# A change to a kernel

A Trainium2 kernel in Tile for eight cores. Each change is traced through the code before it is run; then its result is given, and at the end why.

## The inputs

From the reference program:

~~~python
kernel_name = 'mk_prb_d1_jaxref_r4_bb15a5'
~~~

The reference program's inputs, by name, type and shape, before any split over the cores:

~~~text
L0_attn_x: bfloat16 [2, 2048, 256]
L0_attn_w_down_q: bfloat16 [128, 256]
L0_attn_w_down_kv: bfloat16 [128, 256]
L0_attn_w_up_q: bfloat16 [1024, 128]
L0_attn_w_up_k: bfloat16 [1024, 128]
L0_attn_w_up_v: bfloat16 [1024, 128]
L0_attn_w_out: bfloat16 [256, 1024]
L0_attn_ln_scale: bfloat16 [256]
L0_attn_ln_bias: bfloat16 [256]
L0_ffn_router_w: bfloat16 [256, 16]
L0_ffn_w_gate_up: bfloat16 [16, 256, 512]
L0_ffn_w_down: bfloat16 [16, 256, 256]
~~~

## The kernel

This version passes the check below.

~~~python
import numpy as np
import concourse.bass as bass
from concourse import mybir
F32 = mybir.dt.float32
F16 = mybir.dt.float16
BF16 = mybir.dt.bfloat16
AF = mybir.ActivationFunctionType
ALU = mybir.AluOpType
AX = mybir.AxisListType
EPS = 1e-5
U32 = mybir.dt.uint32
I32 = mybir.dt.int32
def input_shard_spec():
    return {
        "L0_attn_x": ("core_a", ("core_b", "hbm"), None),
        "L0_attn_w_up_q": (("core_b", "hbm"), None),
        "L0_attn_w_up_k": (("core_b", "hbm"), None),
        "L0_attn_w_up_v": (("core_b", "hbm"), None),
    }
def _rope_tables():
    inv = (1.0 / 10000.0 ** (np.arange(0, 64, 2, dtype=np.float32) / 64)).astype(np.float32)
    t = np.arange(2048, dtype=np.float32)
    fr = np.outer(t, inv)
    cos = np.concatenate([np.cos(fr), np.cos(fr)], -1)[:, ::2]
    sin = np.concatenate([np.sin(fr), np.sin(fr)], -1)[:, ::2]
    idx = (np.arange(128) % 64) // 2
    return cos[:, idx].T.astype(np.float16), sin[:, idx].T.astype(np.float16)
def kernel(tc, ins, outs):
    nc = tc.nc
    x, out = ins["L0_attn_x"], outs[0]
    cos_np, sin_np = _rope_tables()
    cos_d = nc.inline_tensor(np.ascontiguousarray(cos_np), name="rope_cos")
    sin_d = nc.inline_tensor(np.ascontiguousarray(sin_np), name="rope_sin")
    id_d = nc.inline_tensor(np.eye(128, dtype=np.float16), name="ident16")
    tri = np.triu(np.ones((16, 16))).T.reshape(-1)
    rc_np = np.concatenate(
        [np.arange(16), 64 * np.arange(8), tri, np.arange(128), np.repeat(np.arange(32), 16)]
    ).astype(np.float16)
    rc_d = nc.inline_tensor(np.tile(rc_np, (128, 1)), name="route_const")
    up_d = nc.inline_tensor(np.triu(np.ones((128, 128)), 1).astype(np.float16), name="upper16")
    tok_d = nc.inline_tensor(
        (np.arange(128)[:, None] + 128 * np.arange(4)[None, :]).astype(np.float32), name="tok_ids"
    )
    xnd = nc.dram_tensor("xn_scratch", [512, 256], F16)
    ys = nc.dram_tensor("ys_scratch", [2048, 256], F16)
    pid_pe = nc.tensor.partition_id()
    a_pe = nc.tensor.snap((pid_pe // 4) * 4)
    from contextlib import ExitStack
    with ExitStack() as es:
        cp = es.enter_context(tc.sbuf_pool(name="const", bufs=1))
        wp = es.enter_context(tc.sbuf_pool(name="work", bufs=2))
        pb = es.enter_context(tc.sbuf_pool(name="pt", bufs=4))
        ps = es.enter_context(tc.psum_pool(name="ps", bufs=1))
        def psB(shape=(128, 512), dt=F32):
            return ps.tile(list(shape), dt, name="psR", tag="R", bufs=6)
        po = [ps.tile([128, 2, 2, 65], F32, name=f"psO{r}") for r in range(2)]
        def warm(n):
            t = psB()
            for _ in range(n):
                nc.tensor.matmul(t[:], wrm[:, 0:128], wrm[:], start=True, stop=True)
        ms = ExitStack()
        ms.enter_context(tc.manual_schedule(engines=None))
        wrm = cp.tile([128, 512], F16, name="wrm")
        nc.vector.memset(wrm[:], 0.0)
        dm = cp.tile([128, 2], F32, name="dm")
        nc.gpsimd.memset(dm[:], 1.0)
        nc.scalar.activation(dm[:, 0:1], dm[:, 1:2], AF.Sqrt)
        xo = cp.tile([128, 4, 256], BF16, name="xo")
        xov = x[0].rearrange("(g p) d -> p g d", p=128)
        for b in range(2):
            nc.sync.dma_start(out=xo[:, 2 * b : 2 * b + 2, :], in_=xov[:, 2 * b : 2 * b + 2, :])
        id16 = cp.tile([128, 128], F16, name="id16")
        nc.sync.dma_start(out=id16[:], in_=id_d[:, :])
        lnr = cp.tile([4, 128], BF16, name="lnr")
        nc.sync.dma_start(out=lnr[0:2, :], in_=ins["L0_attn_ln_scale"][:].rearrange("(h p) -> h p", p=128))
        nc.sync.dma_start(out=lnr[2:4, :], in_=ins["L0_attn_ln_bias"][:].rearrange("(h p) -> h p", p=128))
        wdn = cp.tile([128, 2, 256], BF16, name="wdn")
        nc.sync.dma_start(out=wdn[:, 1, :], in_=ins["L0_attn_w_down_kv"][:, :])
        nc.sync.dma_start(out=wdn[:, 0, :], in_=ins["L0_attn_w_down_q"][:, :])
        wup = cp.tile([128, 3, 2, 128], BF16, name="wup")
        for i, n in ((1, "k"), (0, "q"), (2, "v")):
            nc.sync.dma_start(
                out=wup[:, i, :, :], in_=ins[f"L0_attn_w_up_{n}"][:, :].rearrange("(a p) c -> p a c", p=128)
            )
        rw = cp.tile([128, 2, 16], BF16, name="rw")
        nc.scalar.dma_start(out=rw[:], in_=ins["L0_ffn_router_w"][:, :].rearrange("(k p) e -> p k e", p=128))
        rc = cp.tile([128, 920], F16, name="rc")
        nc.scalar.dma_start(out=rc[:], in_=rc_d[:, :])
        upper = cp.tile([128, 128], F16, name="upper")
        nc.scalar.dma_start(out=upper[:], in_=up_d[:, :])
        tok = cp.tile([128, 4], F32, name="tok")
        nc.scalar.dma_start(out=tok[:], in_=tok_d[:, :])
        cosT = cp.tile([128, 2048], F16, name="cosT")
        sinT = cp.tile([128, 2048], F16, name="sinT")
        nc.sync.dma_start(out=cosT[:], in_=cos_d[:, :])
        nc.sync.dma_start(out=sinT[:], in_=sin_d[:, :])
        wout = wp.tile([128, 2, 1024], BF16, name="wout", tag="wgu", bufs=4)
        nc.sync.dma_start(out=wout[:], in_=ins["L0_attn_w_out"][:, :].rearrange("(k p) e -> p k e", p=128))
        ones = cp.tile([128, 128], F16, name="ones")
        nc.gpsimd.memset(ones[:], 1.0)
        one = cp.tile([128, 128], F16, name="one")
        nc.gpsimd.memset(one[:], 0.0)
        nc.gpsimd.memset(one[0:1, :], 1.0)
        nc.gpsimd.memset(one[64:65, :], 1.0)
        NBQ = 4
        bq = [cp.tile([128, 256], F16, name=f"bq{i}") for i in range(NBQ)]
        for i in range(NBQ):
            nc.gpsimd.memset(bq[i][:], 0.0)
        va = cp.tile([128, 16, 4, 65], F16, name="va")
        nc.gpsimd.memset(va[:, :, :, 64:65], 1.0)
        warm(9)
        qg = [cp.tile([128, 128], F16, name="cq0"), cp.tile([128, 3, 128], F16, name="cq1")]
        ckv = cp.tile([128, 512], F16, name="ckv")
        cRk = cp.tile([128, 8, 512], F16, name="cRk")
        cRq0 = cp.tile([128, 8, 128], F16, name="cRq0")
        cRq1 = cp.tile([128, 8, 3, 128], F16, name="cRq1")
        ots = [cp.tile([128, 8, 2, 128], F16, name=f"ot{g}") for g in range(4)]
        recvs = [cp.tile([128, 8, 256], F16, name=f"recv{g}") for g in range(4)]
        fins = [cp.tile([128, 256], BF16, name=f"fin{g}") for g in range(4)]
        evs = [cp.tile([128, 8, 256], BF16, name=f"every{g}") for g in range(4)]
        cc = es.enter_context(
            tc.collective(replica_groups=[list(range(8))], shared_outs=[t[:] for t in [cRk, cRq0, cRq1] + recvs + evs], sems=11)
        )
        st = cp.tile([128, 4, 6], F32, name="st")
        mv = cp.tile([128, 4, 2], F32, name="mv")
        idb = cp.tile([128, 128], BF16, name="idb")
        for t in range(4):
            nc.vector.bn_stats(st[:, t, :], xo[:, t, :])
            if t == 1:
                nc.vector.tensor_copy(idb[:], id16[:])
        for t in range(4):
            nc.vector.bn_aggr(mv[:, t, :], st[:, t, :])
        rs = cp.tile([128, 2, 4], F32, name="rs")
        nc.vector.tensor_scalar(rs[:, 0, :], mv[:, :, 1], 1.0 + EPS, EPS * EPS, op0=ALU.mult, op1=ALU.add)
        nc.vector.tensor_scalar(rs[:, 1, :], mv[:, :, 1], EPS, None, op0=ALU.add)
        nc.scalar.activation(rs[:], rs[:], AF.Sqrt)
        plr = psB([128, 4], BF16)
        nc.tensor.transpose(plr[:], lnr[:], idb[0:4, 0:4])
        lnf = cp.tile([128, 4], F32, name="lnf")
        nc.vector.tensor_copy(lnf[:], plr[:])
        lnb = cp.tile([128, 2], BF16, name="lnb")
        nc.vector.tensor_copy(lnb[:], plr[:, 2:4])
        nc.vector.reciprocal(rs[:], rs[:])
        wds = cp.tile([128, 2, 2, 128], F16, name="wds")
        wdu = cp.tile([128, 2, 2, 128], BF16, name="wdu")
        cbias = cp.tile([128, 2], F32, name="cbias")
        for i in (1, 0):
            pw = psB([128, 2, 128], BF16)
            for h in range(2):
                nc.tensor.transpose(pw[:, h, :], wdn[:, i, h * 128 : h * 128 + 128], idb[:])
            nc.scalar.copy(wdu[:, i], pw[:])
        xh = cp.tile([128, 4, 256], F16, name="xh")
        base = cp.tile([128, 4, 256], F32, name="base")
        xn16 = cp.tile([128, 4, 256], F16, name="xn16")
        for t in range(4):
            nc.vector.tensor_scalar(
                xh[:, t, :], xo[:, t, :], mv[:, t, 0:1], rs[:, 0, t : t + 1], op0=ALU.subtract, op1=ALU.mult
            )
        pcs = {}
        for i in (1, 0):
            pcs[i] = psB([128, 1], F32)
            for h in range(2):
                nc.tensor.matmul(pcs[i][:], wdu[:, i, h, :], lnb[:, h : h + 1], start=h == 0, stop=h == 1)
        warm(2)
        xhT = [cp.tile([128, 512], F16, name=f"xhT{h}") for h in range(2)]
        for h in range(2):
            nc.vector.tensor_scalar(wds[:, 1, h, :], wdu[:, 1, h, :], lnf[:, h : h + 1], None, op0=ALU.mult)
        for h in range(2):
            pt = psB([128, 512], F16)
            for t in range(4):
                nc.tensor.transpose(pt[:, t * 128 : t * 128 + 128], xh[:, t, h * 128 : h * 128 + 128], id16[:])
            if h == 0:
                nc.scalar.copy(xhT[0][:], pt[:])
            else:
                nc.vector.tensor_copy(xhT[1][:], pt[:])
        for i in (1, 0):
            nc.vector.tensor_copy(cbias[:, i : i + 1], pcs[i][:])
        for h in range(2):
            nc.vector.tensor_scalar(wds[:, 0, h, :], wdu[:, 0, h, :], lnf[:, h : h + 1], None, op0=ALU.mult)
        pc = psB()
        for h in range(2):
            nc.tensor.matmul(pc[:], wds[:, 1, h, :], xhT[h][:], start=h == 0, stop=h == 1)
        nc.scalar.activation(ckv[:], pc[:], AF.Identity, bias=cbias[:, 1:2])
        cc.remote_dma_broadcast_einops(cRk[:], ckv[:], remote_sem=cc.sems[8], repeat="R p f -> S p R f")
        cc.wait_inc(cc.sems[8], 16, acquire=[cRk[:]])
        pc = psB()
        for h in range(2):
            nc.tensor.matmul(pc[:], wds[:, 0, h, :], xhT[h][:], start=h == 0, stop=h == 1)
        nc.scalar.activation(qg[0][:], pc[:, 0:128], AF.Identity, bias=cbias[:, 0:1])
        cc.remote_dma_broadcast_einops(cRq0[:], qg[0][:], remote_sem=cc.sems[9], repeat="R p f -> S p R f")
        cc.wait_inc(cc.sems[9], 16, acquire=[cRq0[:]])
        nc.scalar.activation(
            qg[1][:], pc[:, 128:512].rearrange("p (g f) -> p g f", g=3), AF.Identity, bias=cbias[:, 0:1]
        )
        cc.remote_dma_broadcast_einops(
            cRq1[:].rearrange("p r g f -> p r (g f)"),
            qg[1][:].rearrange("p g f -> p (g f)"),
            remote_sem=cc.sems[10],
            repeat="R p f -> S p R f",
        )
        cc.wait_inc(cc.sems[10], 16, acquire=[cRq1[:]])
        for t in range(4):
            nc.vector.tensor_scalar(
                xn16[:, t, :], xo[:, t, :], mv[:, t, 0:1], rs[:, 1, t : t + 1], op0=ALU.subtract, op1=ALU.mult
            )
        nc.sync.dma_start(out=xnd[:, :].rearrange("(g p) d -> p g d", p=128), in_=xn16[:])
        def base_init(t):
            nc.gpsimd.tensor_scalar(
                base[:, t, :], xo[:, t, :], mv[:, t, 0:1], rs[:, 1, t : t + 1], op0=ALU.subtract, op1=ALU.mult
            )
            nc.gpsimd.tensor_tensor(base[:, t, :], base[:, t, :], xo[:, t, :], op=ALU.add)
        wuT = cp.tile([128, 2, 2, 256], F16, name="wuT")
        wvT = cp.tile([128, 256], F16, name="wvT")
        for i in (1, 0, 2):
            pw = psB([128, 2, 128], BF16)
            for h in range(2):
                nc.tensor.transpose(pw[:, h, :], wup[:, i, h, :], idb[:])
            pwf = pw[:].rearrange("p a b -> p (a b)")
            if i == 2:
                nc.scalar.copy(wvT[:], pwf)
            else:
                sc = 0.125 if i == 0 else 1.0
                nc.scalar.activation(wuT[:, i, 0, :], pwf, AF.Copy, scale=sc)
                src = wuT[:, i, 0, :].rearrange("p (i two) -> p i two", two=2)
                dst = wuT[:, i, 1, :].rearrange("p (i two) -> p i two", two=2)
                nc.vector.tensor_scalar(dst[:, :, 0:1], src[:, :, 1:2], -1.0, None, op0=ALU.mult)
                nc.vector.tensor_copy(dst[:, :, 1:2], src[:, :, 0:1])
        qT = [cp.tile([128, 4, 4, 128], F16, name=f"qT{j}") for j in range(2)]
        kT = [cp.tile([128, 2048], F16, name=f"kT{j}") for j in range(2)]
        woT = cp.tile([128, 8, 256], BF16, name="woT")
        def rope(i, j, n, mode):
            pr = []
            for r in range(2):
                p_ = psB((128, 4, 128))
                if i == 1:
                    rhs = cRk[:, bass.ds(a_pe + n, 1), :].rearrange("p o f -> p (o f)")
                else:
                    rhs = cRq1[:, bass.ds(a_pe, 4), n - 1, :] if n else cRq0[:, bass.ds(a_pe, 4), :]
                nc.tensor.matmul(p_[:], wuT[:, i, r, j * 128 : j * 128 + 128], rhs, start=True, stop=True)
                pr.append(p_)
            if i == 1:
                dst = kT[j][:, n * 512 : n * 512 + 512].rearrange("p (c f) -> p c f", c=4)
                tabs = [t[:, n * 512 : n * 512 + 512].rearrange("p (c f) -> p c f", c=4) for t in (cosT, sinT)]
            else:
                dst = qT[j][:, n]
                tabs = [
                    t[:].rearrange("p (c g f) -> p g c f", c=4, g=4)[:, n] for t in (cosT, sinT)
                ]
            tt = [wp.tile([128, 4, 128], F16, name=f"t{r}") for r in range(2)]
            ev = [wp.tile([128, 4, 128], F16, name=f"ev{r}") for r in range(2)]
            for r in range(2):
                nc.scalar.copy(ev[r][:], pr[r][:])
            nc.vector.tensor_tensor(tt[0][:], ev[0][:], tabs[0], op=ALU.mult)
            (nc.vector if mode < 2 else nc.gpsimd).tensor_tensor(tt[1][:], ev[1][:], tabs[1], op=ALU.mult)
            (nc.vector if mode == 0 else nc.gpsimd).tensor_tensor(dst, tt[0][:], tt[1][:], op=ALU.add)
        def vproj(t2):
            pv = psB()
            for u in range(2):
                t = t2 * 2 + u
                nc.tensor.matmul(
                    pv[:, u * 256 : u * 256 + 256],
                    cRk[:, bass.ds(a_pe + t // 4, 1), (t % 4) * 128 : (t % 4) * 128 + 128].rearrange(
                        "p o f -> p (o f)"
                    ),
                    wvT[:],
                    start=True,
                    stop=True,
                )
            nc.scalar.copy(va[:, 2 * t2 : 2 * t2 + 2, :, 0:64], pv[:].rearrange("p (u h d) -> p u h d", u=2, h=4))
        def wo_t(t2):
            pw = psB([128, 2, 2, 128], BF16)
            for t in range(2):
                for h in range(2):
                    tt = 2 * t2 + t
                    nc.tensor.transpose(pw[:, t, h, :], wout[:, h, tt * 128 : tt * 128 + 128], idb[:])
            nc.scalar.copy(woT[:, 2 * t2 : 2 * t2 + 2, :], pw[:].rearrange("p t a b -> p t (a b)"))
        xnT = [cp.tile([128, 512], F16, name=f"xnT{h}") for h in range(2)]
        for h in range(2):
            pt = psB([128, 512], F16)
            for g in range(4):
                nc.tensor.transpose(pt[:, g * 128 : g * 128 + 128], xn16[:, g, h * 128 : h * 128 + 128], id16[:])
            if h == 0:
                nc.scalar.copy(xnT[0][:], pt[:])
            else:
                nc.vector.tensor_copy(xnT[1][:], pt[:])
        warm(3)
        lps = psB((128, 4, 16))
        for g in range(4):
            for h in range(2):
                nc.tensor.matmul(
                    lps[:, g, :], xnT[h][:, g * 128 : g * 128 + 128], rw[:, h, :], start=h == 0, stop=h == 1
                )
        lg = cp.tile([128, 4, 16], F32, name="lg")
        nc.vector.tensor_copy(lg[:], lps[:])
        m8 = cp.tile([128, 4, 8], F32, name="m8")
        i8 = cp.tile([128, 4, 8], U32, name="i8")
        for g in range(4):
            nc.vector.max(m8[:, g, :], lg[:, g, :])
        for g in range(4):
            nc.vector.max_index(i8[:, g, :], m8[:, g, :], lg[:, g, :])
        ix = cp.tile([128, 4, 2], F32, name="ix")
        nc.vector.tensor_copy(ix[:], i8[:, :, 0:2])
        mk = [cp.tile([128, 4, 16], F16, name=f"mk{k}") for k in range(2)]
        for k in range(2):
            nc.vector.tensor_tensor(
                mk[k][:],
                rc[:, 0:16].unsqueeze(1).to_broadcast([128, 4, 16]),
                ix[:, :, k].unsqueeze(2).to_broadcast([128, 4, 16]),
                op=ALU.is_equal,
            )
        mm = cp.tile([128, 4, 16], F16, name="mm")
        nc.vector.tensor_tensor(mm[:], mk[0][:], mk[1][:], op=ALU.add)
        pps = psB((128, 5, 16))
        for g in (4, 0, 1, 2, 3):
            for g2 in range(min(g + 1, 4)):
                nc.tensor.matmul(
                    pps[:, g, :],
                    (upper if g2 == g else ones)[:],
                    mm[:, g2, :],
                    start=g2 == 0,
                    stop=g2 == min(g, 3),
                )
        warm(2)
        tb = cp.tile([128, 16, 8], F32, name="tb")
        nc.vector.tensor_tensor(
            tb[:],
            rc[:, 16:24].unsqueeze(1).to_broadcast([128, 16, 8]),
            pps[:, 4, :].unsqueeze(2).to_broadcast([128, 16, 8]),
            op=ALU.is_lt,
        )
        nb = cp.tile([128, 16], F32, name="nb")
        nc.vector.tensor_reduce(nb[:], tb[:], axis=AX.X, op=ALU.add)
        t3 = cp.tile([128, 16, 16], F32, name="t3")
        nc.vector.tensor_tensor(
            t3[:],
            nb[:].unsqueeze(1).to_broadcast([128, 16, 16]),
            rc[:, 24:280].rearrange("p (a b) -> p a b", a=16),
            op=ALU.mult,
        )
        ce = cp.tile([128, 16], F32, name="ce")
        nc.vector.tensor_reduce(ce[:], t3[:], axis=AX.X, op=ALU.add)
        s64 = cp.tile([128, 16], F32, name="s64")
        nc.vector.tensor_tensor(s64[:], ce[:], nb[:], op=ALU.subtract)
        nc.vector.tensor_scalar(s64[:], s64[:], 64.0, None, op0=ALU.mult)
        sl_ = cp.tile([128, 4, 16], F32, name="sl_")
        nc.vector.tensor_tensor(
            sl_[:], pps[:, 0:4, :], s64[:].unsqueeze(1).to_broadcast([128, 4, 16]), op=ALU.add
        )
        rope(1, 0, 0, 0)
        idx = cp.tile([128, 2, 4], I32, name="idx")
        tp = cp.tile([128, 2, 4, 16], F32, name="tp")
        sf = cp.tile([128, 2, 4], F32, name="sf")
        for k in range(2):
            nc.vector.tensor_tensor(tp[:, k], sl_[:], mk[k][:], op=ALU.mult)
        nc.vector.tensor_reduce(sf[:], tp[:], axis=AX.X, op=ALU.add)
        nc.vector.tensor_scalar(idx[:], sf[:], 2047.0, None, op0=ALU.min)
        lohi = cp.tile([128, 2, 2, 4], I32, name="lohi")
        nc.vector.tensor_scalar(lohi[:, 0], idx[:], 127, None, op0=ALU.bitwise_and)
        nc.vector.tensor_scalar(lohi[:, 1], idx[:], 7, None, op0=ALU.logical_shift_right)
        lof = cp.tile([128, 2, 8], F16, name="lof")
        nc.vector.tensor_copy(lof[:], lohi[:].rearrange("p a k g -> p a (k g)"))
        rope(0, 0, 0, 0)
        rope(1, 0, 1, 1)
        rope(1, 0, 2, 1)
        inv = cp.tile([128, 16], I32, name="inv")
        blk = cp.tile([1, 32], I32, name="blk")
        def route_tail():
            LO = cp.tile([128, 8, 128], F16, name="LO")
            nc.vector.tensor_tensor(
                LO[:],
                rc[:, 280:408].unsqueeze(1).to_broadcast([128, 8, 128]),
                lof[:, 0, :].unsqueeze(2).to_broadcast([128, 8, 128]),
                op=ALU.is_equal,
            )
            HI = cp.tile([128, 8, 16], F16, name="HI")
            nc.vector.tensor_tensor(
                HI[:],
                rc[:, 0:16].unsqueeze(1).to_broadcast([128, 8, 16]),
                lof[:, 1, :].unsqueeze(2).to_broadcast([128, 8, 16]),
                op=ALU.is_equal,
            )
            HT = cp.tile([128, 2, 4, 16], F16, name="HT")
            nc.vector.tensor_tensor(
                HT[:],
                HI[:].rearrange("p (k g) e -> p k g e", k=2),
                tok[:].unsqueeze(1).unsqueeze(3).to_broadcast([128, 2, 4, 16]),
                op=ALU.mult,
            )
            pin = psB((128, 16))
            for i in range(8):
                nc.tensor.matmul(
                    pin[:], LO[:, i, :], HT[:].rearrange("p k g e -> p (k g) e")[:, i, :], start=i == 0, stop=i == 7
                )
            nc.vector.tensor_copy(inv[:], pin[:])
            bt = cp.tile([1, 32, 16], F32, name="bt")
            nc.vector.tensor_tensor(
                bt[:],
                ce[0:1, :].unsqueeze(1).to_broadcast([1, 32, 16]),
                rc[0:1, 408:920].rearrange("p (a b) -> p a b", a=32),
                op=ALU.is_le,
            )
            bf = cp.tile([1, 32], F32, name="bf")
            nc.vector.tensor_reduce(bf[:], bt[:], axis=AX.X, op=ALU.add)
            nc.vector.tensor_scalar(blk[:], bf[:], 15.0, None, op0=ALU.min)
        wk = cp.tile([128, 2, 4], F32, name="wk")
        def route_w():
            e2 = cp.tile([128, 4], F32, name="e2")
            nc.vector.tensor_tensor(e2[:], m8[:, :, 1], m8[:, :, 0], op=ALU.subtract)
            nc.scalar.activation(e2[:], e2[:], AF.Exp)
            sm_ = cp.tile([128, 4], F32, name="sm_")
            nc.vector.tensor_scalar(sm_[:], e2[:], 2.0, 2.0, op0=ALU.mult, op1=ALU.add)
            nc.vector.reciprocal(wk[:, 0, :], sm_[:])
            nc.vector.tensor_tensor(wk[:, 1, :], wk[:, 0, :], e2[:], op=ALU.mult)
        ygs = {}
        xsl = {}
        def ffn_g(P):
            xsl[P] = wp.tile([128, 256], F16, name="xsl", bufs=4)
            nc.gpsimd.indirect_dma_start(
                out=xsl[P][:],
                out_offset=None,
                in_=xnd[:, :],
                in_offset=bass.IndirectOffsetOnAxis(ap=inv[:, P : P + 1], axis=0),
            )
        xsT = {}
        gts = {}
        wds_ = {}
        def ffn_t(P):
            pt = psB((128, 2, 128), F16)
            for h in range(2):
                nc.tensor.transpose(pt[:, h, :], xsl[P][:, h * 128 : h * 128 + 128], id16[:])
            xsT[P] = wp.tile([128, 2, 128], F16, name="xsT", bufs=2)
            nc.scalar.copy(xsT[P][:], pt[:])
        def ffn_w(P):
            wgu = wp.tile([128, 2, 2, 512], BF16, name="wgu", tag="wgu", bufs=4)
            wdw = wp.tile([128, 2, 2, 256], BF16, name="wdw", tag="wdw", bufs=4)
            for i in range(2):
                b = 2 * P + i
                e = nc.values_load(
                    blk[0:1, b : b + 1],
                    engines=[mybir.EngineType.SP],
                    min_val=0,
                    max_val=15,
                    skip_runtime_bounds_check_because="a count of 16 flags, clamped to 15",
                )
                nc.sync.dma_start(
                    out=wgu[:, i],
                    in_=ins["L0_ffn_w_gate_up"][bass.ds(e, 1)].rearrange("o (k p) f -> p (o k) f", p=128),
                )
                nc.sync.dma_start(
                    out=wdw[:, i], in_=ins["L0_ffn_w_down"][bass.ds(e, 1)].rearrange("o (k p) f -> p (o k) f", p=128)
                )
            wds_[P] = (wgu, wdw)
        def ffn_gu(P):
            wgu = wds_[P][0]
            pg = psB((128, 4, 128))
            for i in range(2):
                for fb in range(4):
                    for h in range(2):
                        nc.tensor.matmul(
                            pg[:, fb, i * 64 : i * 64 + 64],
                            wgu[:, i, h, fb * 128 : fb * 128 + 128],
                            xsT[P][:, h, i * 64 : i * 64 + 64],
                            start=h == 0,
                            stop=h == 1,
                        )
            th = wp.tile([128, 2, 128], F32, name="th")
            nc.scalar.activation(th[:], pg[:, 0:2, :], AF.Tanh, scale=0.5)
            gu = wp.tile([128, 4, 128], F32, name="gu")
            nc.scalar.copy(gu[:], pg[:])
            v = wp.tile([128, 2, 128], F32, name="v")
            nc.gpsimd.tensor_tensor(v[:], gu[:, 0:2, :], gu[:, 2:4, :], op=ALU.mult)
            nc.gpsimd.tensor_tensor(th[:], th[:], v[:], op=ALU.mult)
            gts[P] = wp.tile([128, 2, 128], F16, name="gt", bufs=3)
            nc.gpsimd.tensor_tensor(gts[P][:], th[:], v[:], op=ALU.add)
        def ffn_d(P):
            py = psB((128, 256))
            for f in range(2):
                for i in range(2):
                    nc.tensor.matmul(
                        py[i * 64 : i * 64 + 64, :],
                        gts[P][:, f, i * 64 : i * 64 + 64],
                        wds_[P][1][:, i, f, :],
                        start=f == 0,
                        stop=f == 1,
                    )
            ysb = wp.tile([128, 256], F16, name="ysb", bufs=3)
            nc.scalar.copy(ysb[:], py[:])
            nc.sync.dma_start(out=ys[P * 128 : P * 128 + 128, :], in_=ysb[:])
        def ffn_td(i):
            if i < 16:
                ffn_t(i)
            if i >= 2:
                ffn_d(i - 2)
        def ffn_g1(P):
            ffn_gu(P)
        def ffn_comb(g):
            if not ygs:
                ygs[0] = wp.tile([128, 2, 4, 256], F16, name="yg", tag="wgu", bufs=4)
            yg = ygs[0]
            for k in range(2):
                nc.gpsimd.indirect_dma_start(
                    out=yg[:, k, g, :],
                    out_offset=None,
                    in_=ys[:, :],
                    in_offset=bass.IndirectOffsetOnAxis(ap=idx[:, k, g : g + 1], axis=0),
                )
            for k in range(2):
                yw = wp.tile([128, 256], F32, name="yw")
                nc.gpsimd.tensor_scalar(yw[:], yg[:, k, g, :], wk[:, k, g : g + 1], None, op0=ALU.mult)
                nc.gpsimd.tensor_tensor(base[:, g, :], base[:, g, :], yw[:], op=ALU.add)
        units = [(g, j, u) for g in range(4) for j in range(2) for u in range(2)]
        mps = {}
        def a_step(w, i):
            g, j, u = units[w]
            qt, n = i // 4, i % 4
            if i == 0:
                mps[w] = wp.tile([128, 2, 2, 4], F32, name="mp")
            pas = [psB(), psB()]
            for h in range(2):
                nc.tensor.matmul(
                    pas[h][:],
                    qT[j][h * 64 : h * 64 + 64, g, 2 * u + qt, :],
                    kT[j][h * 64 : h * 64 + 64, n * 512 : n * 512 + 512],
                    start=True,
                    stop=True,
                )
            for h in range(2):
                nc.vector.tensor_reduce(mps[w][:, h, qt, n : n + 1], pas[h][:], axis=AX.X, op=ALU.max)
            if i == 7:
                nm = wp.tile([128, 2, 2], F16, name="nm16")
                nc.vector.tensor_reduce(nm[:], mps[w][:], axis=AX.X, op=ALU.max, negate=True)
                for h in range(2):
                    nc.sync.dma_start(
                        out=bq[w % NBQ][h * 64 : h * 64 + 1, :].rearrange("o (p t) -> o p t", t=2), in_=nm[:, h, :]
                    )
        pts = {}
        def s_step(w, k):
            g, j, u = units[w]
            pbs = [psB((128, 2, 256)), psB((128, 2, 256))]
            for kk in range(2):
                kt = 2 * k + kk
                for h in range(2):
                    nc.tensor.matmul(
                        pbs[h][:, kk, :],
                        kT[j][h * 64 : h * 64 + 64, kt * 128 : kt * 128 + 128],
                        qT[j][h * 64 : h * 64 + 64, g, 2 * u : 2 * u + 2, :],
                        start=kk == 0,
                        stop=False,
                        skip_group_check=True,
                    )
            for h in range(2):
                nc.tensor.matmul(
                    pbs[h][:].rearrange("p k (t f) -> p k t f", t=2),
                    one[h * 64 : h * 64 + 64, :],
                    bq[w % NBQ][h * 64 : h * 64 + 64, :]
                    .rearrange("k (p t) -> k t p", t=2)
                    .unsqueeze(1)
                    .to_broadcast([64, 2, 2, 128]),
                    start=False,
                    stop=True,
                    skip_group_check=True,
                )
            pT = pb.tile([128, 2, 2, 256], F16, name="pT")
            for h in range(2):
                nc.scalar.activation(pT[:, h], pbs[h][:], AF.Exp)
            pts[w, k] = pT
        ons = {}
        NU = len(units)
        def av_step(w, k):
            g, j, u = units[w]
            for h in range(2):
                for kk in range(2):
                    kt = 2 * k + kk
                    for qt in range(2):
                        for r in range(2):
                            nc.tensor.matmul(
                                po[r][:, h, qt, :],
                                pts[w, k][r * 64 : r * 64 + 64, h, kk, qt * 128 : qt * 128 + 128],
                                va[r * 64 : r * 64 + 64, kt, 2 * j + h, :],
                                start=kt == 0 and qt == 0 and h == 0,
                                stop=kt == 15,
                                skip_group_check=True,
                            )
            if k == 7:
                lo = wp.tile([128, 2, 2, 65], F32, name="lo")
                nc.scalar.copy(lo[:], po[0][:])
                sm = wp.tile([128, 2, 2, 65], F32, name="sm")
                nc.vector.tensor_tensor(sm[:], lo[:], po[1][:], op=ALU.add)
                rz = wp.tile([128, 2, 2], F32, name="rz")
                nc.vector.reciprocal(rz[:], sm[:, :, :, 64])
                on = wp.tile([128, 2, 2, 64], F16, name="on")
                (nc.vector if w == NU - 1 else nc.gpsimd).tensor_tensor(
                    on[:].rearrange("p t h d -> p h t d"),
                    sm[:, :, :, 0:64],
                    rz[:].unsqueeze(3).to_broadcast([128, 2, 2, 64]),
                    op=ALU.mult,
                )
                ons[w] = on
        def ot_step(w):
            g, j, u = units[w]
            pt_ = psB((128, 2, 128), F16)
            for qt in range(2):
                nc.tensor.transpose(pt_[:, qt, :], ons[w][:, qt, :, :].rearrange("p h d -> p (h d)"), id16[:])
            dst = [ots[g][:, 4 * rep + 2 * u : 4 * rep + 2 * u + 2, j, :] for rep in range(2)]
            nc.vector.tensor_copy(dst[0], pt_[:])
            if w == NU - 1:
                nc.scalar.copy(dst[1], pt_[:])
            else:
                nc.gpsimd.tensor_copy(dst[1], dst[0])
        out_view = out.rearrange("a (c g p) d -> g p (a c) d", g=4, p=128)
        def exchange(g):
            cc.remote_dma_broadcast_einops(
                recvs[g][:],
                ots[g][:].rearrange("p s a b -> p s (a b)"),
                remote_sem=cc.sems[2 * g],
                rearrange="R p S f -> S p R f",
            )
            cc.wait_inc(cc.sems[2 * g], 16, acquire=[recvs[g][:]])
        def finish(g):
            pf = psB((128, 256), F32)
            for r in range(4):
                for j in range(2):
                    nc.tensor.matmul(
                        pf[:],
                        recvs[g][:, bass.ds(a_pe + r, 1), j * 128 : j * 128 + 128].rearrange("p o f -> p (o f)"),
                        woT[:, r * 2 + j, :],
                        start=r == 0 and j == 0,
                        stop=r == 3 and j == 1,
                    )
            nc.vector.tensor_tensor(fins[g][:], pf[:], base[:, g, :], op=ALU.add)
            cc.remote_dma_broadcast_einops(
                evs[g][:], fins[g][:], remote_sem=cc.sems[2 * g + 1], repeat="R p f -> S p R f"
            )
            cc.wait_inc(cc.sems[2 * g + 1], 16, acquire=[evs[g][:]])
        def store(g):
            for hf in range(2):
                (nc.scalar if hf and g == 3 else nc.sync).dma_start(
                    out=out_view[g][:, 4 * hf : 4 * hf + 4, :], in_=evs[g][:, 4 * hf : 4 * hf + 4, :]
                )
        NS = 8 * NU
        LEAD, LAG = 11, 2
        filler = {}
        def at(t, f, *args):
            filler.setdefault(t, []).append(lambda: f(*args))
        at(0, rope, 1, 0, 3, 1)
        at(1, route_tail)
        at(12, route_w)
        for n in range(4):
            at(2 * n + 3, rope, 1, 1, n, 1)
        at(11, rope, 0, 1, 0, 1)
        for t2 in range(8):
            at(2 + 2 * (t2 // 2), vproj, t2)
        TF = [7, 9, 12, 16] + [22 + 7 * i for i in range(14)]
        for P in range(16):
            at(max((TF[P - 1] + 3 if P else TF[0]) - 7, 3), ffn_g, P)
            at(3 if P < 3 else TF[P - 2] + 1, ffn_w, P)
        for i in range(17):
            if i > 0:
                at(TF[i], ffn_g1, i - 1)
            at(TF[i] + 3, ffn_td, i + 1)
        at(TF[0], ffn_td, 0)
        for g in range(4):
            at(20 + 5 * g, base_init, g)
            at(TF[16] + 7 + 4 * g, ffn_comb, g)
            at(110 + 2 * g, wo_t, g)
        for g in range(1, 4):
            for j in range(2):
                at(TF[4 * g + 2 * j - 1], rope, 0, j, g, 2)
        FIN = {(15, 2): 0, (15, 4): 1, (15, 6): 2}
        STO = {(15, 5): 0, (15, 7): 1}
        ms.close()
        with tc.manual_schedule(engines={mybir.EngineType.PE, mybir.EngineType.Pool}):
            for t in range(NS + LEAD + LAG):
                s = t - LEAD
                if t < NS:
                    a_step(t // 8, t % 8)
                if s >= LAG:
                    w, k = divmod(s - LAG, 8)
                    if k == 1:
                        av_step(w, 0)
                    if k != 0:
                        av_step(w, k)
                if 0 <= s < NS:
                    s_step(s // 8, s % 8)
                for f in filler.get(t, ()):
                    f()
                if s >= LAG:
                    if k == 3 and w > 0:
                        ot_step(w - 1)
                        if w % 4 == 0:
                            exchange(w // 4 - 1)
                    if (w, k) in FIN:
                        finish(FIN[w, k])
                    if (w, k) in STO:
                        store(STO[w, k])
            store(2)
            ot_step(NU - 1)
            exchange(3)
            finish(3)
            store(3)
~~~

## The check

Each version is built for the chip and then run in the instruction-level simulator with its race detector on. The run must end, and the outputs must be finite and agree with the reference within bounds. A version can fail by a data race, a semaphore race, a deadlock, NaN or inf, wrong values, a read of memory that it has not written, or a refusal by the build. The simulator fills memory that was never written with NaN and refuses most reads of bytes that still belong to an earlier tile. Tile gives a tile its slot at its first write; tiles of one tag take their slots in the order in which the code first writes them, while other ready work may be reordered; a deadlock over slots is found when the kernel is built. The race detector takes semaphore waits and drains, with what follows from them, as order. Queue order serves between TensorE's matmuls and transposes, except in the row-tile case below; on another engine it does not order a compute instruction's write after an earlier compute instruction's read, whatever the distance. It also counts as data races, when nothing orders them, two engines on one PSUM bank and 32-partition quadrant, reads included; two matmuls from different row tiles of one tiling mode into one bank and quadrant; and two Pool instructions in which different Q7 cores both read or both write the same 16 partitions, the cores being counted from each operand's start partition. A wait on an engine's compute instruction covers its earlier compute instructions. Most reads of SBUF or PSUM bytes last written under another tensor's name are refused, padding included.

## Change 1, to the kernel above

~~~diff
--- before.py
+++ after.py
@@ -34,7 +34,7 @@
     id_d = nc.inline_tensor(np.eye(128, dtype=np.float16), name="ident16")
     tri = np.triu(np.ones((16, 16))).T.reshape(-1)
     rc_np = np.concatenate(
-        [np.arange(16), 64 * np.arange(8), tri, np.arange(128), np.repeat(np.arange(32), 16)]
+        [np.arange(16), 64 * np.arange(8), tri, np.arange(128)]
     ).astype(np.float16)
     rc_d = nc.inline_tensor(np.tile(rc_np, (128, 1)), name="route_const")
     up_d = nc.inline_tensor(np.triu(np.ones((128, 128)), 1).astype(np.float16), name="upper16")
@@ -65,15 +65,15 @@
         dm = cp.tile([128, 2], F32, name="dm")
         nc.gpsimd.memset(dm[:], 1.0)
         nc.scalar.activation(dm[:, 0:1], dm[:, 1:2], AF.Sqrt)
+        id16 = cp.tile([128, 128], F16, name="id16")
+        nc.scalar.dma_start(out=id16[:], in_=id_d[:, :])
+        lnr = cp.tile([4, 128], BF16, name="lnr")
+        nc.scalar.dma_start(out=lnr[0:2, :], in_=ins["L0_attn_ln_scale"][:].rearrange("(h p) -> h p", p=128))
+        nc.scalar.dma_start(out=lnr[2:4, :], in_=ins["L0_attn_ln_bias"][:].rearrange("(h p) -> h p", p=128))
         xo = cp.tile([128, 4, 256], BF16, name="xo")
         xov = x[0].rearrange("(g p) d -> p g d", p=128)
         for b in range(2):
             nc.sync.dma_start(out=xo[:, 2 * b : 2 * b + 2, :], in_=xov[:, 2 * b : 2 * b + 2, :])
-        id16 = cp.tile([128, 128], F16, name="id16")
-        nc.sync.dma_start(out=id16[:], in_=id_d[:, :])
-        lnr = cp.tile([4, 128], BF16, name="lnr")
-        nc.sync.dma_start(out=lnr[0:2, :], in_=ins["L0_attn_ln_scale"][:].rearrange("(h p) -> h p", p=128))
-        nc.sync.dma_start(out=lnr[2:4, :], in_=ins["L0_attn_ln_bias"][:].rearrange("(h p) -> h p", p=128))
         wdn = cp.tile([128, 2, 256], BF16, name="wdn")
         nc.sync.dma_start(out=wdn[:, 1, :], in_=ins["L0_attn_w_down_kv"][:, :])
         nc.sync.dma_start(out=wdn[:, 0, :], in_=ins["L0_attn_w_down_q"][:, :])
@@ -84,18 +84,18 @@
             )
         rw = cp.tile([128, 2, 16], BF16, name="rw")
         nc.scalar.dma_start(out=rw[:], in_=ins["L0_ffn_router_w"][:, :].rearrange("(k p) e -> p k e", p=128))
-        rc = cp.tile([128, 920], F16, name="rc")
-        nc.scalar.dma_start(out=rc[:], in_=rc_d[:, :])
+        wout = wp.tile([128, 2, 1024], BF16, name="wout", tag="wgu", bufs=4)
+        nc.sync.dma_start(out=wout[:], in_=ins["L0_attn_w_out"][:, :].rearrange("(k p) e -> p k e", p=128))
+        rc = cp.tile([128, 408], F16, name="rc")
+        nc.sync.dma_start(out=rc[:], in_=rc_d[:, :])
         upper = cp.tile([128, 128], F16, name="upper")
-        nc.scalar.dma_start(out=upper[:], in_=up_d[:, :])
+        nc.sync.dma_start(out=upper[:], in_=up_d[:, :])
         tok = cp.tile([128, 4], F32, name="tok")
-        nc.scalar.dma_start(out=tok[:], in_=tok_d[:, :])
+        nc.sync.dma_start(out=tok[:], in_=tok_d[:, :])
         cosT = cp.tile([128, 2048], F16, name="cosT")
         sinT = cp.tile([128, 2048], F16, name="sinT")
         nc.sync.dma_start(out=cosT[:], in_=cos_d[:, :])
         nc.sync.dma_start(out=sinT[:], in_=sin_d[:, :])
-        wout = wp.tile([128, 2, 1024], BF16, name="wout", tag="wgu", bufs=4)
-        nc.sync.dma_start(out=wout[:], in_=ins["L0_attn_w_out"][:, :].rearrange("(k p) e -> p k e", p=128))
         ones = cp.tile([128, 128], F16, name="ones")
         nc.gpsimd.memset(ones[:], 1.0)
         one = cp.tile([128, 128], F16, name="one")
@@ -126,8 +126,7 @@
         idb = cp.tile([128, 128], BF16, name="idb")
         for t in range(4):
             nc.vector.bn_stats(st[:, t, :], xo[:, t, :])
-            if t == 1:
-                nc.vector.tensor_copy(idb[:], id16[:])
+        nc.gpsimd.tensor_copy(idb[:], id16[:])
         for t in range(4):
             nc.vector.bn_aggr(mv[:, t, :], st[:, t, :])
         rs = cp.tile([128, 2, 4], F32, name="rs")
@@ -153,7 +152,7 @@
         base = cp.tile([128, 4, 256], F32, name="base")
         xn16 = cp.tile([128, 4, 256], F16, name="xn16")
         for t in range(4):
-            nc.vector.tensor_scalar(
+            (nc.gpsimd if t == 3 else nc.vector).tensor_scalar(
                 xh[:, t, :], xo[:, t, :], mv[:, t, 0:1], rs[:, 0, t : t + 1], op0=ALU.subtract, op1=ALU.mult
             )
         pcs = {}
@@ -320,50 +319,51 @@
                     start=g2 == 0,
                     stop=g2 == min(g, 3),
                 )
-        warm(2)
-        tb = cp.tile([128, 16, 8], F32, name="tb")
-        nc.vector.tensor_tensor(
-            tb[:],
-            rc[:, 16:24].unsqueeze(1).to_broadcast([128, 16, 8]),
-            pps[:, 4, :].unsqueeze(2).to_broadcast([128, 16, 8]),
-            op=ALU.is_lt,
-        )
-        nb = cp.tile([128, 16], F32, name="nb")
-        nc.vector.tensor_reduce(nb[:], tb[:], axis=AX.X, op=ALU.add)
-        t3 = cp.tile([128, 16, 16], F32, name="t3")
-        nc.vector.tensor_tensor(
-            t3[:],
-            nb[:].unsqueeze(1).to_broadcast([128, 16, 16]),
-            rc[:, 24:280].rearrange("p (a b) -> p a b", a=16),
-            op=ALU.mult,
-        )
+        for t2 in range(4):
+            wo_t(t2)
+        rope(1, 0, 0, 0)
+        rope(0, 0, 0, 0)
         ce = cp.tile([128, 16], F32, name="ce")
-        nc.vector.tensor_reduce(ce[:], t3[:], axis=AX.X, op=ALU.add)
-        s64 = cp.tile([128, 16], F32, name="s64")
-        nc.vector.tensor_tensor(s64[:], ce[:], nb[:], op=ALU.subtract)
-        nc.vector.tensor_scalar(s64[:], s64[:], 64.0, None, op0=ALU.mult)
+        idx = cp.tile([128, 2, 4], I32, name="idx")
+        lof = cp.tile([128, 2, 8], F16, name="lof")
         sl_ = cp.tile([128, 4, 16], F32, name="sl_")
-        nc.vector.tensor_tensor(
-            sl_[:], pps[:, 0:4, :], s64[:].unsqueeze(1).to_broadcast([128, 4, 16]), op=ALU.add
-        )
-        rope(1, 0, 0, 0)
-        idx = cp.tile([128, 2, 4], I32, name="idx")
-        tp = cp.tile([128, 2, 4, 16], F32, name="tp")
-        sf = cp.tile([128, 2, 4], F32, name="sf")
-        for k in range(2):
-            nc.vector.tensor_tensor(tp[:, k], sl_[:], mk[k][:], op=ALU.mult)
-        nc.vector.tensor_reduce(sf[:], tp[:], axis=AX.X, op=ALU.add)
-        nc.vector.tensor_scalar(idx[:], sf[:], 2047.0, None, op0=ALU.min)
-        lohi = cp.tile([128, 2, 2, 4], I32, name="lohi")
-        nc.vector.tensor_scalar(lohi[:, 0], idx[:], 127, None, op0=ALU.bitwise_and)
-        nc.vector.tensor_scalar(lohi[:, 1], idx[:], 7, None, op0=ALU.logical_shift_right)
-        lof = cp.tile([128, 2, 8], F16, name="lof")
-        nc.vector.tensor_copy(lof[:], lohi[:].rearrange("p a k g -> p a (k g)"))
-        rope(0, 0, 0, 0)
-        rope(1, 0, 1, 1)
-        rope(1, 0, 2, 1)
+        def route_cnt():
+            tb = cp.tile([128, 16, 8], F32, name="tb")
+            nc.vector.tensor_tensor(
+                tb[:],
+                rc[:, 16:24].unsqueeze(1).to_broadcast([128, 16, 8]),
+                pps[:, 4, :].unsqueeze(2).to_broadcast([128, 16, 8]),
+                op=ALU.is_lt,
+            )
+            nb = cp.tile([128, 16], F32, name="nb")
+            nc.vector.tensor_reduce(nb[:], tb[:], axis=AX.X, op=ALU.add)
+            t3 = cp.tile([128, 16, 16], F32, name="t3")
+            nc.vector.tensor_tensor(
+                t3[:],
+                nb[:].unsqueeze(1).to_broadcast([128, 16, 16]),
+                rc[:, 24:280].rearrange("p (a b) -> p a b", a=16),
+                op=ALU.mult,
+            )
+            nc.vector.tensor_reduce(ce[:], t3[:], axis=AX.X, op=ALU.add)
+            s64 = cp.tile([128, 16], F32, name="s64")
+            nc.vector.tensor_tensor(s64[:], ce[:], nb[:], op=ALU.subtract)
+            nc.vector.tensor_scalar(s64[:], s64[:], 64.0, None, op0=ALU.mult)
+            nc.vector.tensor_tensor(
+                sl_[:], pps[:, 0:4, :], s64[:].unsqueeze(1).to_broadcast([128, 4, 16]), op=ALU.add
+            )
+        def route_idx():
+            tp = cp.tile([128, 2, 4, 16], F32, name="tp")
+            sf = cp.tile([128, 2, 4], F32, name="sf")
+            for k in range(2):
+                nc.vector.tensor_tensor(tp[:, k], sl_[:], mk[k][:], op=ALU.mult)
+            nc.vector.tensor_reduce(sf[:], tp[:], axis=AX.X, op=ALU.add)
+            nc.vector.tensor_scalar(idx[:], sf[:], 2047.0, None, op0=ALU.min)
+            lohi = cp.tile([128, 2, 2, 4], I32, name="lohi")
+            nc.vector.tensor_scalar(lohi[:, 0], idx[:], 127, None, op0=ALU.bitwise_and)
+            nc.vector.tensor_scalar(lohi[:, 1], idx[:], 7, None, op0=ALU.logical_shift_right)
+            nc.vector.tensor_copy(lof[:], lohi[:].rearrange("p a k g -> p a (k g)"))
         inv = cp.tile([128, 16], I32, name="inv")
-        blk = cp.tile([1, 32], I32, name="blk")
+        blk = cp.tile([32, 1], I32, name="blk")
         def route_tail():
             LO = cp.tile([128, 8, 128], F16, name="LO")
             nc.vector.tensor_tensor(
@@ -392,14 +392,10 @@
                     pin[:], LO[:, i, :], HT[:].rearrange("p k g e -> p (k g) e")[:, i, :], start=i == 0, stop=i == 7
                 )
             nc.vector.tensor_copy(inv[:], pin[:])
-            bt = cp.tile([1, 32, 16], F32, name="bt")
-            nc.vector.tensor_tensor(
-                bt[:],
-                ce[0:1, :].unsqueeze(1).to_broadcast([1, 32, 16]),
-                rc[0:1, 408:920].rearrange("p (a b) -> p a b", a=32),
-                op=ALU.is_le,
-            )
-            bf = cp.tile([1, 32], F32, name="bf")
+        def route_blk():
+            bt = cp.tile([32, 16], F32, name="bt")
+            nc.vector.tensor_scalar(bt[:], ce[0:32, :], tok[0:32, 0:1], None, op0=ALU.is_le)
+            bf = cp.tile([32, 1], F32, name="bf")
             nc.vector.tensor_reduce(bf[:], bt[:], axis=AX.X, op=ALU.add)
             nc.vector.tensor_scalar(blk[:], bf[:], 15.0, None, op0=ALU.min)
         wk = cp.tile([128, 2, 4], F32, name="wk")
@@ -436,7 +432,7 @@
             for i in range(2):
                 b = 2 * P + i
                 e = nc.values_load(
-                    blk[0:1, b : b + 1],
+                    blk[b : b + 1, 0:1],
                     engines=[mybir.EngineType.SP],
                     min_val=0,
                     max_val=15,
@@ -512,7 +508,7 @@
         mps = {}
         def a_step(w, i):
             g, j, u = units[w]
-            qt, n = i // 4, i % 4
+            qt, n = (i % 2, i // 2) if w == 0 else (i // 4, i % 4)
             if i == 0:
                 mps[w] = wp.tile([128, 2, 2, 4], F32, name="mp")
             pas = [psB(), psB()]
@@ -642,15 +638,19 @@
         filler = {}
         def at(t, f, *args):
             filler.setdefault(t, []).append(lambda: f(*args))
-        at(0, rope, 1, 0, 3, 1)
-        at(1, route_tail)
-        at(12, route_w)
+        for n in range(1, 4):
+            at(2 * n - 2, rope, 1, 0, n, 1)
+        at(1, route_cnt)
+        at(3, route_idx)
+        at(5, route_blk)
+        at(6, route_tail)
+        at(13, route_w)
         for n in range(4):
-            at(2 * n + 3, rope, 1, 1, n, 1)
-        at(11, rope, 0, 1, 0, 1)
+            at(2 * n + 5, rope, 1, 1, n, 2 if n else 1)
+        at(12, rope, 0, 1, 0, 1)
         for t2 in range(8):
-            at(2 + 2 * (t2 // 2), vproj, t2)
-        TF = [7, 9, 12, 16] + [22 + 7 * i for i in range(14)]
+            at(4 + 2 * (t2 // 2), vproj, t2)
+        TF = [10, 13, 16, 19] + [22 + 7 * i for i in range(14)]
         for P in range(16):
             at(max((TF[P - 1] + 3 if P else TF[0]) - 7, 3), ffn_g, P)
             at(3 if P < 3 else TF[P - 2] + 1, ffn_w, P)
@@ -662,7 +662,6 @@
         for g in range(4):
             at(20 + 5 * g, base_init, g)
             at(TF[16] + 7 + 4 * g, ffn_comb, g)
-            at(110 + 2 * g, wo_t, g)
         for g in range(1, 4):
             for j in range(2):
                 at(TF[4 * g + 2 * j - 1], rope, 0, j, g, 2)
~~~

### Trace

1. The hunks, in order.
 - `rc_np` loses `np.repeat(np.arange(32), 16)`.
 - `id16` and `lnr` loads move from `nc.sync` to `nc.scalar`, ahead of `xo`.
 - `wout` (tag `wgu`, 4 slots) loads earlier; `rc` becomes [128, 408]; `rc`, `upper` and `tok` go to `nc.sync`.
 - The `idb` copy moves to gpsimd after all four `bn_stats`.
 - `xh` for t = 3 is computed on gpsimd.
 - `warm(2)` goes; four `wo_t` and two `rope` calls follow `pps`; the routing block splits into `route_cnt` and `route_idx`; `blk` becomes [32, 1].
 - `route_tail` loses its block part to `route_blk`, which uses `ce[0:32, :]` and `tok[0:32, 0:1]`.
 - `ffn_w` reads `blk[b : b + 1, 0:1]`.
 - `a_step` changes its (qt, n) order for w = 0.
 - The filler times and `TF` change; the late `wo_t` fillers go.

2. Does the narrower `rc` still cover its readers? The length is 16 + 8 + 256 + 128 = 408. The slices left are 0:16, 16:24, 24:280 and 280:408. The old 408:920 read went with the `bt` tensor_tensor. The width and the constant agree.

3. Do the moved loads still precede their readers? `id16` is loaded, then read by `nc.gpsimd.tensor_copy(idb[:], id16[:])`, and `idb` is first used in the transpose of `lnr` after that. `wout` is written before `wo_t` in code. `rc`, `upper` and `tok` are written well ahead of the routing. All are plain copies with no cast, which the Trainium skill permits on SP and ACT. No problem here.

4. Are the new Pool operands legal? `idb`, `id16`, `xh`, `xo`, `mv` and `rs` are all SBUF, so the Trainium skill's ban on GpSimd touching PSUM is not met. Every operand starts at partition 0 and spans 128, so each core stays on its own 16 partitions. The `xh[:, 3, :]` write precedes its transposes in code.

5. The block computation: `bt` has shape [32, 16], `ce[0:32, :]` has [32, 16], and `tok[0:32, 0:1]` is a [32, 1] fp32 scalar holding 0..31. `ce` is the same on every partition, since `pps[:, 4, :]` comes from an all-ones stationary operand. Partition b therefore counts the entries with ce <= b, as row b of the old `bt` did. `blk` [32, 1] with `blk[b : b + 1, 0:1]` names the same value, and b reaches 2 · 15 + 1 = 31. The arithmetic is sound.

6. Does `pps` hold its PSUM slot too long? Tag R has 6 slots. After `pps` is written come four `wo_t` tiles, two tiles from each of two ropes, then at t = 0 two from `a_step` and two from `rope(1, 0, 1, 1)`, and at t = 1 two more from `a_step`, before `route_cnt` reads `pps`. That is 14 tiles with `pps` live. If slots come from a free pool, five remain and each of the others is released by a copy or reduction of its own, so the sequence moves. Only a strictly rotating assignment would make the sixth successor wait on `pps`. The printed lines do not show such a rotation, so this stays a possible, not a certain, trouble.

7. Now `a_step` for w = 0: `(i % 2, i // 2)` gives n = 0, 0, 1, 1, 2, 2, 3, 3 over t = 0..7. `kT[0]` column block n is written by `at(2 * n - 2, rope, 1, 0, n, 1)`, that is at t = 0, 2, 4 for n = 1, 2, 3. Fillers run after `a_step` in one trip. Reads of n = 1 begin at t = 2, of n = 2 at t = 4 and of n = 3 at t = 6. Each follows its write. `qT[0][:, 0]` is written by the early `rope(0, 0, 0, 0)`. The mp columns are all filled by i = 7.

8. The j = 1 operands: `rope(1, 1, n, ...)` runs at t = 5, 7, 9, 11, and `rope(0, 1, 0, 1)` at t = 12. Unit w = 2 is the first with j = 1 and starts at t = 16. `vproj` runs at t = 4, 6, 8, 10, two per trip; the first `av_step` is at s = LAG + 1 = 3, t = 14. Both are in time.

9. Which trip writes the routing results? `at(1, route_cnt)` writes `ce` and `sl_`; `at(3, route_idx)` writes `idx` and `lof`; `at(5, route_blk)` writes `blk` through `nc.vector.tensor_scalar(blk[:], bf[:], 15.0, None, op0=ALU.min)`; `at(6, route_tail)` writes `inv` through `nc.vector.tensor_copy(inv[:], pin[:])`. Among themselves the order is right. These are the only writers of `blk` and `inv`; no memset touches them.

10. Which trip reads them? `at(max((TF[P - 1] + 3 if P else TF[0]) - 7, 3), ffn_g, P)`, with TF = [10, 13, 16, 19, 22, 29, ...].
 - P = 0: max(10 - 7, 3) = 3.
 - P = 1: max(10 + 3 - 7, 3) = 6, after `route_tail` in that trip's list, because `route_tail` was appended earlier.
 - P = 2: 13 + 3 - 7 = 9.
 - P = 15: TF[14] + 3 - 7 = 92 - 4 = 88.
 
 So `ffn_g(0)` alone comes early, at t = 3. It passes `ap=inv[:, P : P + 1]` to the indirect DMA three trips before the first write of `inv`.

11. Could the t = 3 list itself contain the writer? It holds `route_idx`, then `ffn_g(0)`, `ffn_w(0)`, `ffn_w(1)` and `ffn_w(2)`. `route_idx` writes `idx` and `lof`, not `inv`. In the old code `at(1, route_tail)` stood before t = 3, and that is what the constant 3 relied on.

12. The second reader: `at(3 if P < 3 else TF[P - 2] + 1, ffn_w, P)` puts P = 0, 1, 2 at t = 3. Each calls `nc.values_load(blk[b : b + 1, 0:1], ...)` for b = 0..5, while `route_blk` runs at t = 5. P = 3 falls at TF[1] + 1 = 14, which is late enough. Six register loads therefore read `blk` unwritten.

13. Can the scheduler repair this by moving the writes ahead? Dependencies are recorded as the instructions are traced. At the trace of `ffn_g(0)` no earlier instruction has written `inv`, so no read-after-write edge exists; the later copy can only be ordered after the read. Pool is in manual order as well, so `ffn_g(0)` keeps its place. The same holds for `blk` on SP. Both tiles are single-slot `cp` tiles whose slot comes with the first write, so at these reads they have neither data nor address.

14. The remaining places: the first `ffn_w` trio plus `wout` is exactly four `wgu` tiles, and `wout` is now free early. `ffn_t(0)` at t = 10 follows `ffn_g(0)` and would transpose rows picked by unwritten indices. `idx` has its reader in `ffn_comb`, past t = 100. `wk` from t = 13 is likewise early enough.

15. Weighing: the reads of `inv` and `blk` at t = 3, ahead of their only writers at t = 6 and t = 5, are certain on every schedule, since the traced order carries no edge from the writers. The long life of `pps` is only a possible slot deadlock. The build may itself object to reading an unwritten tile, but the nature of the fault is still a read of memory that was never written. The forecast is a failure of that kind, met first at `ffn_g(0)` or the `values_load` beside it.

Verdict before the run: it reads memory that it has not written, or goes out of bounds (chance of passing: 3 in 100).

### Result

The version read memory that it had not written, or went out of bounds.

~~~text
concourse.bass_interp.WorkerFailure: Worker process crashed during simulation: 1 (exit code 1), 2 (exit code 1), 3 (exit code 1), 4 (exit code 1), 5 (exit code 1), 6 (exit code 1), 7 (exit code 1), 8 (exit code 1)
Worker 1 raised RuntimeError: Attempt to read data for sbuf tensor blk_427 (id: 92) accessed memory that's uninitialized
(The other workers' errors are in this exception's `raised`, and on stderr.)
~~~

## Trying a fix

Steps 9 to 13 found this fault. Worker 1's message names blk_427 (id: 92), the `blk` tile that step 12 sees loaded at t = 3 before `route_blk` at t = 5. Step 10 gives its twin, `inv` at t = 3 before t = 6. Both floors need mending.

~~~diff
--- before.py
+++ after.py
@@ -653,6 +653,6 @@
         TF = [10, 13, 16, 19] + [22 + 7 * i for i in range(14)]
         for P in range(16):
-            at(max((TF[P - 1] + 3 if P else TF[0]) - 7, 3), ffn_g, P)
-            at(3 if P < 3 else TF[P - 2] + 1, ffn_w, P)
+            at(max((TF[P - 1] + 3 if P else TF[0]) - 7, 6), ffn_g, P)
+            at(6 if P < 3 else TF[P - 2] + 1, ffn_w, P)
         for i in range(17):
             if i > 0:
~~~

At t = 6 `route_tail` was appended first, so `ffn_g(0)` follows the write of `inv`, and the three `ffn_w` calls follow `route_blk` at t = 5. `ffn_t(0)` at t = 10 and `ffn_gu(0)` at t = 13 still come later. The `wgu` count stays at four. The risk is what the early crash hid: the partition-wise `blk` loads, the long-lived `pps`, or a race in the moved work. None shows in the code, so a pass is likely. Chance of passing: 86 in 100.

The patched version passed the check.

The pass confirms the order of the patched lines; it was not run on a chip. The patch cures the fault. `ffn_g(0)` cannot go below trip 6. For `ffn_w` trip 5 would also serve, since `route_blk` was appended first, so the first three `ffn_w` calls stand one trip later than they must. Neither half was tested alone, so no run showed the `inv` read failing by itself.

## Why change 1 failed

Most reads of a tile, the loads of `blk` and the index read of `inv` among them, need a write that is traced before them. Tile follows the accesses in traced order, so it draws no edge of its own that makes a load wait for a write that the code reaches only in a later trip.

In the passing kernel the constant 3 was safe on both lines, because `at(1, route_tail)` wrote `blk` and `inv` two trips earlier. The change moved the writers and left that constant.

The fault would matter on a chip as well: by the code, the expert numbers would come from whatever bytes `blk` held and could choose the wrong weights, and `skip_runtime_bounds_check_because` leaves out the load's own range check.

The trace in hindsight. Steps 9, 10 and 12 decided it: writers at t = 5 and t = 6, readers at t = 3.

Step 6 counts right: four `wo_t` tiles, four rope tiles, two from `a_step` and two from `rope(1, 0, 1, 1)` at t = 0, and two from `a_step` at t = 1 make 14. It left the slot rotation as a guess. The first result already spoke against a deadlock there, since that run got past the build. The patched version keeps the same order of tiles up to `route_cnt` and passed, so the doubt closes.

Step 13 goes too far in "neither data nor address": the version was built, and the message reports an access to the memory of `blk`, so an address was there and only the data was missing. Its remark on manual order holds for Pool alone, since SP is not in `engines={mybir.EngineType.PE, mybir.EngineType.Pool}`; for `blk` the missing edge is what counts. Step 15 left open which read would be met first; the message names only that of `blk`.

To carry over. When a change moves the producer of any tile to a later trip of a hand-written schedule, recompute every consumer's trip, including floor constants such as the 3 in `max(..., 3)`, and check that each write is traced before its read.
